# Layer-normalised block attention gated by a routed mixture of experts

A Trainium2 kernel in raw Bass, and a series of changes to it. Each change is traced through the code, then its result is given.

The kernel first folds the attention weights into constants, normalises `x` batch by batch, routes every row to an expert, and scatters the rows into `sorted_x` in expert order. A loop over expert tiles then transposes each row tile, runs two split-precision matrix products with a Gelu between them, and stores the gate to `sorted_g`. An attention loop over `B` batches of `TPB` tiles follows; Pool gathers each tile's gate, multiplies it with the attention result in `half_s`, adds `x`, and `sp` stores the sum. Each engine runs its own stream inside one `nc.Block()`, and named semaphores with running counts order every hand-over. Tensors of the expert phase are allocated on the `experts` stack, which closes before the attention buffers are allocated.

## The inputs

The reference program's inputs, by name, type and shape:

~~~text
L0_attn_x: float32 [4, 1024, 256]
L0_attn_Wq: float32 [256, 256]
L0_attn_bq: float32 [256]
L0_attn_Wk: float32 [256, 256]
L0_attn_bk: float32 [256]
L0_attn_Wv: float32 [256, 256]
L0_attn_bv: float32 [256]
L0_attn_Wo: float32 [256, 256]
L0_attn_bo: float32 [256]
L0_ffn_Wr: float32 [256, 8]
L0_ffn_br: float32 [8]
L0_ffn_W1: float32 [8, 256, 1024]
L0_ffn_b1: float32 [8, 1024]
L0_ffn_W2: float32 [8, 1024, 256]
L0_ffn_b2: float32 [8, 256]
~~~

## The kernel

This version passes the check below. Parts that the changes do not touch are left out, as marked.

~~~python
from contextlib import ExitStack
import concourse.bass as bass
from concourse import mybir
P = 128
F32 = mybir.dt.float32
F32R = mybir.dt.float32r
I32 = mybir.dt.int32
ALU = mybir.AluOpType
ACT = mybir.ActivationFunctionType
X = mybir.AxisListType.X
LN_EPS = 1e-5
BASE_THETA, K_SIGMOID, K_TANH, K_RELU = 0.5, 0.2, 0.15, 0.1
def block_attention_moe(nc, x, Wq, bq, Wk, bk, Wv, bv, Wo, bo, Wr, br, W1, b1, W2, b2, out):
    B, S, D = x.shape
    E, _, H = W1.shape
    DC = D // P
    HC = H // P
    TPB = S // P
    NT = B * TPB
    MAX_TILES = NT + E - 1
    HALF = S // 2
    SM = E + 2
    VW = D + 2
# ... lines 24 to 26 left out
    sorted_x = nc.dram_tensor("sorted_x", ((MAX_TILES + 1) * P, D), F32, kind="Internal").ap()
    sorted_g = nc.dram_tensor("sorted_g", (MAX_TILES * P, D), F32, kind="Internal").ap()
    with ExitStack() as ctx:
        def sb(name, shape, dt=F32):
            return ctx.enter_context(nc.sbuf_tensor(name, shape, dt))
        def sem(name):
            return ctx.enter_context(nc.semaphore(name))
        ps = ctx.enter_context(nc.psum_tensor("ps", [P, 8, 512], F32))
        ident = sb("ident", [P, P])
        before = sb("before", [P, P])
        ones = sb("ones", [P, P])
        zeros = sb("zeros", [P, D])
        bias_rows = sb("bias_rows", [E * HC + 3 * DC, P])
        bias_cols = sb("bias_cols", [P, E * HC + 3 * DC])
        BQ, BK, BV = E * HC, E * HC + DC, E * HC + 2 * DC
        bo_row = sb("bo_row", [1, D])
        br_all = sb("br_all", [P, E])
        b2_all = sb("b2_all", [P, E * D])
        kappa = sb("kappa", [P, 1])
        r_col = sb("r_col", [P, DC])
        attn_const = sb("attn_const", [P, D])
        M_hi, M_lo = sb("M_hi", [P, DC, D], F32R), sb("M_lo", [P, DC, D], F32R)
        G_hi, G_lo = sb("G_hi", [P, DC, D], F32R), sb("G_lo", [P, DC, D], F32R)
# ... lines 50 to 57 left out
        rstd = sb("rstd", [P, TPB])
        logits = sb("logits", [P, E, NT])
        c_all = sb("c_all", [P, NT])
        slot_i = sb("slot_i", [P, NT], I32)
        first_tile = sb("first_tile", [P, E + 1], I32)
        qkvo_in, small_in, b2_in = sem("qkvo_in"), sem("small_in"), sem("b2_in")
        x_in = [sem(f"x_in{b}") for b in range(B)]
        x_ready = sem("x_ready")
        masks_ready, pool_step = sem("masks_ready"), sem("pool_step")
        dve_step = sem("dve_step")
        const_pe, const_act, const_dve = sem("const_pe"), sem("const_act"), sem("const_dve")
        zeros_ready, fill_done, tail_filled = sem("zeros_ready"), sem("fill_done"), sem("tail_filled")
        passed = sem("passed")
        var_ready, std_ready, ln_step = sem("var_ready"), sem("std_ready"), sem("ln_step")
        xn_ready, xn_kept = sem("xn_ready"), sem("xn_kept")
        lnT_done, lnT_hi, lnT_lo = sem("lnT_done"), sem("lnT_hi"), sem("lnT_lo")
        logits_done, logits_kept = sem("logits_done"), sem("logits_kept")
        onehot_ready, counts_done = sem("onehot_ready"), sem("counts_done")
        slots_ready, scattered = sem("slots_ready"), sem("scattered")
        w1_in, w2_in, w_split = sem("w1_in"), sem("w2_in"), sem("w_split")
        row_in, rowT_done, rowT_hi, rowT_ready = (sem("row_in"), sem("rowT_done"), sem("rowT_hi"),
                                                  sem("rowT_ready"))
        hid_done, gelu_done, hid_hi, hid_ready = (sem("hid_done"), sem("gelu_done"),
                                                  sem("hid_hi"), sem("hid_ready"))
        y_done, y_biased, y_tanh, g_ready, g_stored = (sem("y_done"), sem("y_biased"),
# ... lines 83 to 111 left out
        with ExitStack() as experts:
            def ex(name, shape, dt=F32):
                return experts.enter_context(nc.sbuf_tensor(name, shape, dt))
# ... lines 115 to 120 left out
            rowT_h, rowT_l = ex("rowT_h", [P, DC, P], F32R), ex("rowT_l", [P, DC, P], F32R)
            hid = ex("hid", [P, HC, P])
            hid_h, hid_l = ex("hid_h", [P, HC, P], F32R), ex("hid_l", [P, HC, P], F32R)
            y_sb, y_t, g_sb = ex("y_sb", [P, D]), ex("y_t", [P, D]), ex("g_sb", [P, D])
        u_hi, u_lo = sb("u_hi", [P, DC, S], F32R), sb("u_lo", [P, DC, S], F32R)
        v_hi, v_lo = sb("v_hi", [P, TPB, VW], F32R), sb("v_lo", [P, TPB, VW], F32R)
        theta = sb("theta", [P, 2, S])
        tanh_s = sb("tanh_s", [P, S])
        relu_s = sb("relu_s", [P, S])
        neg_max = sb("neg_max", [P, 2, 2])
        pT_hi, pT_lo = sb("pT_hi", [P, TPB, P], F32R), sb("pT_lo", [P, TPB, P], F32R)
        c_cur = sb("c_cur", [P, 2, TPB])
        rden = sb("rden", [P, 2])
        half_s = sb("half_s", [P, 2, D])
        g_tile = sb("g_tile", [P, 2, D])
        x_tile = sb("x_tile", [P, 2, D])
        slot_cur = sb("slot_cur", [P, 2], I32)
        block = ctx.enter_context(nc.Block())
        b1_rows = b1.rearrange("e (c p) -> (e c) p", p=P)
        chunked = lambda w: w.rearrange("(c p) n -> p c n", p=P)
        S_BANK, PT_BANK, O_BANK = 0, 4, 6
        GROUPS = [(0, 4), (4, 6), (6, 8)]
        NG = len(GROUPS)
        HID_BANKS = [0, 1, 2, 3, 5, 7]
        HB = len(HID_BANKS)
        def hid_ps(j):
            return ps[:, HID_BANKS[j % HB], (j // HB) * P:(j // HB + 1) * P]
        JT, JU, JV = 4, 4, TPB
        JOBS = JT + JU + JV
        KA = K_SIGMOID / 2
        KT, KR = K_TANH / KA, K_RELU / KA
        def wait_apart(engine, semaphore, value):
            engine.wait_ge(semaphore, value)
            engine.sem_inc(passed, 1)
        @block.sync
        def _(sp):
            for b in range(B):
                sp.dma_start(xn_all[:, b * TPB:(b + 1) * TPB, :],
                             x_rows[b * S:(b + 1) * S, :].rearrange("(i p) d -> p i d", p=P)
                             ).then_inc(x_in[b], 16)
            sp.wait_ge(zeros_ready, 1)
            sp.dma_start(sorted_x.rearrange("(i p) d -> p i d", p=P),
                         zeros[:, :].rearrange("p (a d) -> p a d", a=1)
                         .to_broadcast([P, MAX_TILES + 1, D])).then_inc(fill_done, 16)
            sp.dma_start(sorted_g[NT * P:, :].rearrange("(i p) d -> p i d", p=P),
                         zeros[:, :].rearrange("p (a d) -> p a d", a=1)
                         .to_broadcast([P, MAX_TILES - NT, D])).then_inc(tail_filled, 16)
            sp.wait_ge(tail_filled, 16)
            sp.sem_inc(g_stored, 16)
            for b in range(B):
                sp.wait_ge(x_in[b], 16)
                sp.sem_inc(x_ready, 1)
            sp.wait_ge(scattered, 16 * NT)
            sp.wait_ge(slots_ready, 1)
            sp.dma_start(row[:, :], sorted_x[0:P, :]).then_inc(row_in, 16)
            with sp.Fori(0, E) as e:
                t0 = sp.value_load(first_tile[0:1, bass.ds(e, 1)], min_val=0, max_val=MAX_TILES - 1)
                t1 = sp.value_load(first_tile[0:1, bass.ds(e + 1, 1)], min_val=1, max_val=MAX_TILES)
                with sp.Fori(t0, t1) as t:
                    sp.wait_ge(rowT_done, t + 1)
                    sp.dma_start(row[:, :], sorted_x[bass.ds(t * P + P, P), :]).then_inc(row_in, 16)
                    sp.wait_ge(g_ready, t + 1)
                    sp.dma_start(sorted_g[bass.ds(t * P, P), :], g_sb[:, :]).then_inc(g_stored, 16)
            sp.wait_ge(xn_kept, B + 1)
            sp.dma_start(xn_cur[:, :, :], xn_all[:, 0:TPB, :]).then_inc(cur_in, 16)
            for j in range(2):
                sp.dma_start(x_tile[:, j, :], x_rows[j * P:(j + 1) * P, :]).then_inc(xt_in[j], 16)
            def batch(b, last):
                if not last:
                    sp.wait_ge(prep_done, b * JOBS + JT)
                    sp.dma_start(xn_cur[:, :, :], xn_all[:, bass.ds(b * TPB + TPB, TPB), :]
                                 ).then_inc(cur_in, 16)
                for j in range(TPB):
                    sp.wait_ge(out_ready, b * TPB + j + 1)
                    sp.dma_start(out_rows[bass.ds(b * S + j * P, P), :], g_tile[:, j % 2, :]
                                 ).then_inc(out_sent[j % 2], 16)
                    if not (last and j + 2 >= TPB):
                        sp.dma_start(x_tile[:, j % 2, :], x_rows[bass.ds(b * S + (j + 2) * P, P), :]
                                     ).then_inc(xt_in[j % 2], 16)
            with sp.Fori(0, B - 1) as b:
                batch(b, False)
            batch(B - 1, True)
            for j in range(2):
                sp.wait_ge(out_sent[j], 16 * NT // 2)
        @block.gpsimd
        def _(pool):
            nc.gpsimd.memset(zeros[:, :], 0.0).then_inc(zeros_ready, 1)
            nc.gpsimd.memset(ident[:, :], 0.0).then_inc(pool_step, 1)
            nc.gpsimd.memset(before[:, :], 1.0).then_inc(pool_step, 1)
            pool.wait_ge(pool_step, 2)
            nc.gpsimd.affine_select(out=ident[:, :], in_=ident[:, :], compare_op=ALU.not_equal, fill=1.0,
                                    base=0, pattern=[[-1, P]], channel_multiplier=1).then_inc(masks_ready, 1)
            nc.gpsimd.affine_select(out=before[:, :], in_=before[:, :], compare_op=ALU.is_gt, fill=0.0,
                                    base=0, pattern=[[1, P]], channel_multiplier=-1).then_inc(masks_ready, 1)
            nc.gpsimd.iota(expert_id[:, :, :], pattern=[[1, E], [0, NT]], base=0, channel_multiplier=0,
                           allow_small_or_imprecise_dtypes=True).then_inc(masks_ready, 1)
            pool.sem_inc(xn_kept, 1)
            with pool.Fori(0, B) as b:
                wait_apart(pool, xn_ready, b + 1)
                nc.gpsimd.tensor_copy(xn_all[:, bass.ds(b * TPB, TPB), :], xn_cur[:, :, :]).then_inc(xn_kept, 1)
            pool.wait_ge(fill_done, 16)
            pool.wait_ge(slots_ready, 1)
            pool.wait_ge(xn_kept, B + 1)
            for i in range(NT):
                pool.indirect_dma_start(sorted_x, bass.IndirectOffsetOnAxis(ap=slot_i[:, i:i + 1], axis=0),
                                        xn_all[:, i, :], None).then_inc(scattered, 16)
            def load_weights(e):
                pool.dma_start(w1_raw[:, :, :], W1[bass.ds(e, 1)].rearrange(
                    "a (c p) n -> p (a c) n", p=P)).then_inc(w1_in, 16)
                pool.dma_start(w2_raw[:, :, :], W2[bass.ds(e, 1)].rearrange(
                    "a (c p) n -> p (a c) n", p=P)).then_inc(w2_in, 16)
            def split_weights(e, par):
                wait_apart(pool, w1_in, e * 16 + 16)
                nc.gpsimd.tensor_copy(w1_hi[par][:, :, :], w1_raw[:, :, :]).then_inc(w_split, 1)
                pool.wait_ge(w_split, e * 4 + 1)
                nc.gpsimd.tensor_tensor(w1_lo[par][:, :, :], w1_raw[:, :, :],
                                        w1_hi[par][:, :, :].bitcast(F32), ALU.subtract).then_inc(w_split, 1)
                wait_apart(pool, w2_in, e * 16 + 16)
                nc.gpsimd.tensor_copy(w2_hi[par][:, :, :], w2_raw[:, :, :]).then_inc(w_split, 1)
                pool.wait_ge(w_split, e * 4 + 3)
                nc.gpsimd.tensor_tensor(w2_lo[par][:, :, :], w2_raw[:, :, :],
                                        w2_hi[par][:, :, :].bitcast(F32), ALU.subtract).then_inc(w_split, 1)
            for e in range(2):
                if e:
                    pool.wait_ge(w_split, e * 4)
                load_weights(e)
                split_weights(e, e)
            with pool.Fori(1, E // 2) as pair:
                for par in range(2):
                    e = pair * 2 + par
                    pool.wait_ge(w_split, e * 4)
                    load_weights(e)
                    tiles = pool.value_load(first_tile[0:1, bass.ds(e - 1, 1)], min_val=1, max_val=MAX_TILES)
                    pool.wait_ge(y_done, tiles)
                    split_weights(e, par)
            total = pool.value_load(first_tile[0:1, E:E + 1], min_val=E, max_val=MAX_TILES)
            pool.wait_ge(g_stored, total * 16 + 16)
            def gather(n, par):
                nc.gpsimd.tensor_copy(slot_cur[:, par:par + 1], slot_i[:, bass.ds(n, 1)]).then_inc(slot_ready, 1)
                wait_apart(pool, slot_ready, n + 1)
                pool.indirect_dma_start(g_tile[:, par, :], None, sorted_g,
                                        bass.IndirectOffsetOnAxis(ap=slot_cur[:, par:par + 1], axis=0)
                                        ).then_inc(g_in[par], 16)
            for n in range(2):
                gather(n, n)
            pool.sem_inc(scaled, 2)
            def batch(b, last):
                for j in range(TPB):
                    n, par = b * TPB + j, j % 2
                    turn = b * (TPB // 2) + j // 2 + 1
                    pool.wait_ge(half_s_ready, n + 1)
                    pool.wait_ge(g_in[par], turn * 16)
                    nc.gpsimd.tensor_tensor(g_tile[:, par, :], half_s[:, par, :], g_tile[:, par, :],
                                            ALU.mult).then_inc(scaled, 1)
                    pool.wait_ge(scaled, n + 3)
                    pool.wait_ge(xt_in[par], turn * 16)
                    nc.gpsimd.tensor_tensor(g_tile[:, par, :], g_tile[:, par, :], x_tile[:, par, :],
                                            ALU.add).then_inc(out_ready, 1)
                    if not (last and j + 2 >= TPB):
                        pool.wait_ge(out_sent[par], turn * 16)
                        gather(n + 2, par)
            with pool.Fori(0, B - 1) as b:
                batch(b, False)
            batch(B - 1, True)
        @block.scalar
        def _(act):
            for dst, src in ((wq_raw, Wq), (wk_raw, Wk), (wv_raw, Wv), (wo_raw, Wo)):
                act.dma_start(dst[:, :, 0:D], chunked(src)).then_inc(qkvo_in, 16)
            act.dma_start(bias_rows[0:E * HC, :], b1_rows).then_inc(small_in, 16)
            for first, src in ((BQ, bq), (BK, bk), (BV, bv)):
                act.dma_start(bias_rows[first:first + DC, :], src.rearrange("(c p) -> c p", p=P)).then_inc(small_in, 16)
            act.dma_start(bo_row[:, :], bo.rearrange("(a d) -> a d", a=1)).then_inc(small_in, 16)
            act.dma_start(br_all[:, :], br.rearrange("(a e) -> a e", a=1).to_broadcast([P, E])).then_inc(small_in, 16)
            act.dma_start(small_w[:, :, 0:E], chunked(Wr)).then_inc(small_in, 16)
            act.dma_start(b2_all[:, :], b2.rearrange("e (a d) -> a (e d)", a=1).to_broadcast([P, E * D])
                          ).then_inc(b2_in, 16)
            act.wait_ge(const_pe, 3)
            for m in range(DC):
                nc.scalar.activation(M_hi[:, m, :], ps[:, 2 + m, 0:D], ACT.Copy)
            nc.scalar.activation(G_hi[:, :, :], ps[:, 5, :].rearrange("p (m d) -> p m d", m=DC), ACT.Copy
                                 ).then_inc(const_act, 1)
            with act.Fori(0, B) as b:
                act.wait_ge(var_ready, b + 1)
                nc.scalar.activation(std[:, :], std[:, :], ACT.Sqrt).then_inc(std_ready, 1)
                for q in range(4):
                    act.wait_ge(lnT_done, b * 4 + q + 1)
                    nc.scalar.activation(xnT_hi[:, q // 2, (q % 2) * HALF:(q % 2 + 1) * HALF], ps[:, q, :],
                                         ACT.Copy).then_inc(lnT_hi, 1)
            def row_high(t):
                act.wait_ge(rowT_done, t + 1)
                nc.scalar.activation(rowT_h[:, :, :], ps[:, 4, 0:D].rearrange("p (c n) -> p c n", c=DC), ACT.Copy
                                     ).then_inc(rowT_hi, 1)
            act.wait_ge(slots_ready, 1)
            row_high(0)
            with act.Fori(0, E) as e:
                t0 = act.value_load(first_tile[0:1, bass.ds(e, 1)], min_val=0, max_val=MAX_TILES - 1)
                t1 = act.value_load(first_tile[0:1, bass.ds(e + 1, 1)], min_val=1, max_val=MAX_TILES)
                with act.Fori(t0, t1) as t:
                    for j in range(HC):
                        act.wait_ge(hid_done, t * HC + j + 1)
                        nc.scalar.activation(hid[:, j, :], hid_ps(j), ACT.Gelu,
                                             bias=bias_cols[:, bass.ds(e * HC + j, 1)]).then_inc(gelu_done, 1)
                    row_high(t + 1)
                    act.wait_ge(y_biased, t + 1)
                    nc.scalar.activation(y_t[:, :], y_sb[:, :], ACT.Tanh, scale=0.5).then_inc(y_tanh, 1)
            def high(n_batch, jobs):
                for q in jobs:
                    act.wait_ge(prep_done, n_batch * JOBS + q + 1)
                    if q < JT:
                        nc.scalar.activation(xnT_hi[:, q // 2, (q % 2) * HALF:(q % 2 + 1) * HALF], ps[:, q % 2, :],
                                             ACT.Copy).then_inc(prep_hi, 1)
                    elif q < JT + JU:
                        m, h = divmod(q - JT, 2)
                        nc.scalar.activation(u_hi[:, m, h * HALF:(h + 1) * HALF], ps[:, q % 2, :], ACT.Identity,
                                             bias=r_col[:, m:m + 1]).then_inc(prep_hi, 1)
                    else:
                        nc.scalar.activation(v_hi[:, q - JT - JU, 0:D], ps[:, q % 2, 0:D], ACT.Copy
                                             ).then_inc(prep_hi, 1)
            def tanhs(n, j, h):
                bank, cols = ps[:, S_BANK + 2 * (j % 2) + h, :], slice(h * HALF, (h + 1) * HALF)
                act.wait_ge(scores_done, n * 2 + h + 1)
                nc.scalar.activation(theta[:, j % 2, cols], bank, ACT.Tanh, bias=c_cur[:, 1, j:j + 1], scale=0.5)
                nc.scalar.activation(tanh_s[:, cols], bank, ACT.Tanh, bias=c_cur[:, 0, j:j + 1])
            def relu(j, h):
                nc.scalar.activation(relu_s[:, h * HALF:(h + 1) * HALF], ps[:, S_BANK + 2 * (j % 2) + h, :], ACT.Relu,
                                     bias=c_cur[:, 0, j:j + 1], scale=KR).then_inc(acts_done, 1)
            def exps(n, j):
                act.wait_ge(theta_done, n + 1)
                for h in range(2):
                    part = theta[:, j % 2, h * HALF:(h + 1) * HALF]
                    nc.scalar.activation(part, part, ACT.Exp, bias=neg_max[:, j % 2, 1:2], scale=-1.0
                                         ).then_inc(exp_done, 1)
            assert KR == 1.0
            def first_tile_acts(nb):
                act.wait_ge(c_ready, nb + 1)
                for h in range(2):
                    tanhs(nb * TPB, 0, h)
                    relu(0, h)
            def batch(b, last):
                for j in range(TPB):
                    n = b * TPB + j
                    if j + 1 < TPB:
                        tanhs(n + 1, j + 1, 0)
                    elif not last:
                        high(b + 1, range(0, JT))
                    act.wait_ge(pT_done, n * 2 + 2)
                    nc.scalar.activation(pT_hi[:, TPB // 2:, :], ps[:, PT_BANK + 1, :].rearrange(
                        "p (c n) -> p c n", n=P), ACT.Copy).then_inc(pT_hi1, 1)
                    if j + 1 < TPB:
                        relu(j + 1, 0)
                        tanhs(n + 1, j + 1, 1)
                        relu(j + 1, 1)
                        exps(n + 1, j + 1)
                    elif not last:
                        high(b + 1, range(JT, JOBS))
                        first_tile_acts(b + 1)
                        exps(n + 1, 0)
# ... lines 378 to 384 left out
        def _(pe):
            mm = nc.tensor.matmul
            def product(dst, a_hi, a_lo, b_hi, b_lo, first, last):
                mm(dst, a_hi, b_hi, start=first, stop=False)
                mm(dst, a_hi, b_lo, start=False, stop=False)
                return mm(dst, a_lo, b_hi, start=False, stop=last)
            pe.wait_ge(masks_ready, 1)
            pe.wait_ge(small_in, 16 * 7)
            nr = E * HC + 3 * DC
            nc.tensor.transpose(ps[:, 0, 0:nr], bias_rows[:, :], ident[0:nr, 0:nr]).then_inc(const_pe, 1)
            pe.wait_ge(qkvo_in, 16 * 4)
            for ec in range(DC):
                for fc in range(DC):
                    last = nc.tensor.transpose(ps[:, 1, ec * D + fc * P:ec * D + (fc + 1) * P],
                                               wo_raw[:, fc, ec * P:(ec + 1) * P], ident[:, :])
            last.then_inc(const_pe, 1)
            pe.wait_ge(const_dve, 1)
            for m in range(DC):
                for ec in range(DC):
# ... lines 404 to 418 left out
            mm(ps[:, 6, 0:D], ones[0:1, :], bo_row[:, :], start=False, stop=True).then_inc(const_pe, 1)
            pe.wait_ge(const_dve, 2)
            with pe.Fori(0, B) as b:
                pe.wait_ge(xn_ready, b + 1)
                for q in range(4):
                    k, i0 = q // 2, (q % 2) * 4
# ... lines 425 to 427 left out
                    last.then_inc(lnT_done, 1)
                pe.wait_ge(lnT_lo, b * 4 + 4)
                for i in range(TPB):
                    for k in range(DC):
# ... lines 432 to 434 left out
                last.then_inc(logits_done, 1)
            pe.wait_ge(onehot_ready, 1)
            pe.wait_ge(masks_ready, 3)
            oh = onehot[:, :, :].rearrange("p e i -> p (e i)")
            mm(ps[:, 5, 0:E * NT], before[:, :], oh, start=True, stop=True)
            mm(ps[:, 6, 0:E * NT], ones[:, :], oh, start=True, stop=True).then_inc(counts_done, 1)
            def turn_row(t):
                pe.wait_ge(row_in, t * 16 + 16)
                for k in range(DC):
                    last = nc.tensor.transpose(ps[:, 4, k * P:(k + 1) * P], row[:, k * P:(k + 1) * P], ident[:, :])
                last.then_inc(rowT_done, 1)
            pe.wait_ge(slots_ready, 1)
            turn_row(0)
            with pe.Fori(0, E // 2) as pair:
                for par in range(2):
                    e = pair * 2 + par
                    t0 = pe.value_load(first_tile[0:1, bass.ds(e, 1)], min_val=0, max_val=MAX_TILES - 1)
                    t1 = pe.value_load(first_tile[0:1, bass.ds(e + 1, 1)], min_val=1, max_val=MAX_TILES)
                    with pe.Fori(t0, t1) as t:
                        pe.wait_ge(w_split, e * 4 + 4)
                        pe.wait_ge(rowT_ready, t + 1)
                        for j in range(HC):
                            if j >= HB:
                                pe.wait_ge(gelu_done, t * HC + j - HB + 1)
                            for k in range(DC):
                                cols = slice(j * P, (j + 1) * P)
                                last = product(hid_ps(j),
                                               w1_hi[par][:, k, cols], w1_lo[par][:, k, cols],
                                               rowT_h[:, k, :], rowT_l[:, k, :], k == 0, k == DC - 1)
                            last.then_inc(hid_done, 1)
                        turn_row(t + 1)
                        for g, (j0, j1) in enumerate(GROUPS):
                            pe.wait_ge(hid_ready, t * NG + g + 1)
                            for j in range(j0, j1):
                                last = product(ps[:, 6, 0:D], hid_h[:, j, :], hid_l[:, j, :],
                                               w2_hi[par][:, j, :], w2_lo[par][:, j, :], j == 0, j == HC - 1)
                        last.then_inc(y_done, 1)
            def prepare(nb, jobs):
                for q in jobs:
                    if q == 0:
                        pe.wait_ge(cur_in, nb * 16 + 16)
                    if q >= 2:
                        pe.wait_ge(prep_ready, nb * JOBS + (max(q - 1, JT) if q >= JT else q - 1))
                    bank = ps[:, S_BANK + q % 2, :]
                    if q < JT:
# ... lines 480 to 496 left out
            def scores(n, j, h):
                for k in range(DC):
                    rows, cols = slice(j * P, (j + 1) * P), slice(h * HALF, (h + 1) * HALF)
                    last = product(ps[:, S_BANK + 2 * (j % 2) + h, :], u_hi[:, k, rows], u_lo[:, k, rows],
                                   xnT_hi[:, k, cols], xnT_lo[:, k, cols], k == 0, k == DC - 1)
                last.then_inc(scores_done, 1)
            def first_scores(nb):
                pe.wait_ge(prep_ready, nb * JOBS + JOBS)
                for h in range(2):
                    scores(nb * TPB, 0, h)
            def batch(b, last_batch):
                for j in range(TPB):
                    n = b * TPB + j
                    if j + 1 < TPB:
                        scores(n + 1, j + 1, 0)
                    elif not last_batch:
                        prepare(b + 1, range(0, JT))
                    for h in range(2):
                        pe.wait_ge(exp_done, n * 2 + h + 1)
                        for i in range(4):
                            last = nc.tensor.transpose(
                                ps[:, PT_BANK + h, i * P:(i + 1) * P],
                                theta[:, j % 2, h * HALF + i * P:h * HALF + (i + 1) * P], ident[:, :])
                        last.then_inc(pT_done, 1)
                    if j + 1 < TPB:
                        scores(n + 1, j + 1, 1)
                    elif not last_batch:
                        prepare(b + 1, range(JT, JT + JU))
                    for i in range(TPB):
                        if i % 4 == 0:
                            pe.wait_ge(pT_ready, n * 2 + i // 4 + 1)
                        last = product(ps[:, O_BANK + j % 2, 0:VW], pT_hi[:, i, :], pT_lo[:, i, :],
                                       v_hi[:, i, :], v_lo[:, i, :], i == 0, i == TPB - 1)
                    last.then_inc(pv_done, 1)
                if not last_batch:
                    prepare(b + 1, range(JT + JU, JOBS))
                    first_scores(b + 1)
# ... lines 534 to 539 left out
        def _(dve):
            v = nc.vector
            steps = [0]
            def step(ins):
                steps[0] += 1
                ins.then_inc(dve_step, 1)
                dve.wait_ge(dve_step, steps[0])
# ... lines 547 to 557 left out
            dve.wait_ge(const_pe, 2)
            v.tensor_copy(woT[:, :, :], ps[:, 1, :].rearrange("p (c f) -> p c f", c=DC)).then_inc(const_dve, 1)
            dve.wait_ge(const_pe, 3)
            dve.wait_ge(const_act, 1)
# ... lines 562 to 571 left out
            v.tensor_tensor(G_lo[:, :, :], ps[:, 5, :].rearrange("p (m d) -> p m d", m=DC),
                            G_hi[:, :, :].bitcast(F32), ALU.subtract).then_inc(const_dve, 1)
            LN_STEPS = 3
            with dve.Fori(0, B) as b:
                dve.wait_ge(x_ready, b + 1)
                for i in range(TPB):
                    last = v.bn_stats(stats[:, i, :], xn_all[:, bass.ds(b * TPB + i, 1), :])
                last.then_inc(ln_step, 1)
                wait_apart(dve, ln_step, b * LN_STEPS + 1)
                for i in range(TPB):
                    last = v.bn_aggr(mean_var[:, i, :], stats[:, i, :])
                last.then_inc(ln_step, 1)
                dve.wait_ge(ln_step, b * LN_STEPS + 2)
                v.tensor_scalar(std[:, :], mean_var[:, :, 1], LN_EPS, None, ALU.add).then_inc(var_ready, 1)
                dve.wait_ge(std_ready, b + 1)
                v.reciprocal(rstd[:, :], std[:, :]).then_inc(ln_step, 1)
                dve.wait_ge(ln_step, b * LN_STEPS + 3)
                dve.wait_ge(xn_kept, b + 1)
                for i in range(TPB):
                    last = v.tensor_scalar(xn_cur[:, i, :], xn_all[:, bass.ds(b * TPB + i, 1), :],
                                           mean_var[:, i, 0:1], rstd[:, i:i + 1], ALU.subtract, ALU.mult)
                last.then_inc(xn_ready, 1)
                for q in range(4):
                    cols = slice((q % 2) * HALF, (q % 2 + 1) * HALF)
# ... lines 596 to 604 left out
            dve.wait_ge(logits_kept, B)
            dve.wait_ge(masks_ready, 3)
            by_token = lambda a: a[:, :, :].rearrange("p e i -> p i e")
            over_experts = lambda a: a[:, :].rearrange("p (a i) -> p a i", a=1).to_broadcast([P, E, NT])
# ... lines 609 to 633 left out
            step(v.tensor_reduce(slot_f[:, :], by_token(running), X, ALU.add))
            v.tensor_copy(slot_i[:, :], slot_f[:, :]).then_inc(slots_ready, 1)
            dve.wait_ge(slots_ready, 1)
            def row_low(t):
                dve.wait_ge(rowT_hi, t + 1)
                v.tensor_tensor(rowT_l[:, :, :], ps[:, 4, 0:D].rearrange("p (c n) -> p c n", c=DC),
                                rowT_h[:, :, :].bitcast(F32), ALU.subtract).then_inc(rowT_ready, 1)
            dve.wait_ge(b2_in, 16)
            row_low(0)
            with dve.Fori(0, E) as e:
                t0 = dve.value_load(first_tile[0:1, bass.ds(e, 1)], min_val=0, max_val=MAX_TILES - 1)
                t1 = dve.value_load(first_tile[0:1, bass.ds(e + 1, 1)], min_val=1, max_val=MAX_TILES)
                with dve.Fori(t0, t1) as t:
                    for g, (j0, j1) in enumerate(GROUPS):
                        dve.wait_ge(gelu_done, t * HC + j1)
                        v.tensor_copy(hid_h[:, j0:j1, :], hid[:, j0:j1, :]).then_inc(hid_hi, 1)
                        dve.wait_ge(hid_hi, t * NG + g + 1)
# ... lines 651 to 656 left out
                    dve.wait_ge(y_tanh, t + 1)
                    dve.wait_ge(g_stored, t * 16 + 16)
                    v.scalar_tensor_tensor(g_sb[:, :], y_t[:, :], 1.0, y_sb[:, :], ALU.add, ALU.mult
                                           ).then_inc(g_ready, 1)
# ... lines 661 to 677 left out
            def batch_c(nb):
                v.tensor_copy(c_cur[:, 0, :], c_all[:, bass.ds(nb * TPB, TPB)])
                v.tensor_scalar(c_cur[:, 1, :], c_all[:, bass.ds(nb * TPB, TPB)], 0.5, None, ALU.mult
                                ).then_inc(c_ready, 1)
            def thetas(n, j):
                for h in range(2):
                    cols = slice(h * HALF, (h + 1) * HALF)
                    part = theta[:, j % 2, cols]
                    dve.wait_ge(acts_done, n * 2 + h + 1)
                    v.scalar_tensor_tensor(part, tanh_s[:, cols], KT, part, ALU.mult, ALU.add).then_inc(mixed, 1)
                    wait_apart(dve, mixed, n * 3 + 2 * h + 1)
                    least = neg_max[:, j % 2, h:h + 1]
                    ins = v.tensor_tensor_reduce(out=part, in0=part, in1=relu_s[:, cols], scale=-KA,
                                                 scalar=3.0e38 if h == 0 else neg_max[:, j % 2, 0:1],
                                                 op0=ALU.add, op1=ALU.min, accum_out=least)
                    ins.then_inc(mixed if h == 0 else theta_done, 1)
                    if h == 0:
                        wait_apart(dve, mixed, n * 3 + 2)
            def finish(n, j):
                dve.wait_ge(pv_done, n + 1)
                v.reciprocal(rden[:, j % 2:j % 2 + 1], ps[:, O_BANK + j % 2, D:D + 1]).then_inc(rden_ready, 1)
                dve.wait_ge(rden_ready, n + 1)
                dve.wait_ge(scaled, n + 1)
                v.scalar_tensor_tensor(half_s[:, j % 2, :], ps[:, O_BANK + j % 2, 0:D], rden[:, j % 2:j % 2 + 1], attn_const[:, :],
                                       ALU.mult, ALU.add).then_inc(half_s_ready, 1)
            def batch(b, last):
                for j in range(TPB):
                    n = b * TPB + j
                    if j == TPB - 1 and not last:
                        low(b + 1, range(0, JT))
                    dve.wait_ge(pT_done, n * 2 + 1)
                    bank = [ps[:, PT_BANK + h, :].rearrange("p (c n) -> p c n", n=P) for h in range(2)]
                    v.tensor_copy(pT_hi[:, 0:4, :], bank[0]).then_inc(pT_hi0, 1)
                    dve.wait_ge(pT_hi0, n + 1)
                    v.tensor_tensor(pT_lo[:, 0:4, :], bank[0], pT_hi[:, 0:4, :].bitcast(F32), ALU.subtract
                                    ).then_inc(pT_ready, 1)
                    dve.wait_ge(pT_hi1, n + 1)
                    v.tensor_tensor(pT_lo[:, 4:8, :], bank[1], pT_hi[:, 4:8, :].bitcast(F32), ALU.subtract
                                    ).then_inc(pT_ready, 1)
                    if j:
                        finish(n - 1, j - 1)
                    if j + 1 < TPB:
                        thetas(n + 1, j + 1)
                    elif not last:
                        low(b + 1, range(JT, JT + JU))
                finish(n, TPB - 1)
                if not last:
                    low(b + 1, range(JT + JU, JOBS))
                    batch_c(b + 1)
                    thetas(n + 1, 0)
# ... lines 728 to 736 left out
_INS = ['L0_attn_x', 'L0_attn_Wq', 'L0_attn_bq', 'L0_attn_Wk', 'L0_attn_bk', 'L0_attn_Wv', 'L0_attn_bv', 'L0_attn_Wo',
        'L0_attn_bo', 'L0_ffn_Wr', 'L0_ffn_br', 'L0_ffn_W1', 'L0_ffn_b1', 'L0_ffn_W2', 'L0_ffn_b2']
def kernel(**inputs):
# ... lines 740 to 745 left out
    for name in _INS:
        a = _np.ascontiguousarray(inputs[name])
        arrays[f"in_{name}_dram"] = a
        args.append(nc.dram_tensor(f"in_{name}_dram", a.shape, _mybir.dt.from_np(a.dtype), kind="ExternalInput").ap())
    shape = tuple(inputs['L0_attn_x'].shape)
    args.append(nc.dram_tensor("out_0_dram", shape, F32, kind="ExternalOutput").ap())
# ... lines 752 to 755 left out
~~~

## The check

Each version is built for the chip and then run in the instruction-level simulator with its race detector on. The run must end, and the outputs must be finite and agree with the reference within bounds. A version can fail by a data race (a PSUM bank conflict among them), a semaphore race, a deadlock, NaN or inf, wrong values, a read of memory that it has not written, or a refusal by the build. The simulator fills memory that was never written with NaN and refuses most reads of bytes that still belong to an earlier tile.

## Change 1, to the kernel above

This one passes the check and is taken as given; some later changes start from it.

~~~diff
--- before.py
+++ after.py
@@ -254,7 +254,7 @@
                     pool.wait_ge(y_done, tiles)
                     split_weights(e, par)
             total = pool.value_load(first_tile[0:1, E:E + 1], min_val=E, max_val=MAX_TILES)
-            pool.wait_ge(g_stored, total * 16 + 16)
+            wait_apart(pool, g_stored, total * 16 + 16)
             def gather(n, par):
                 nc.gpsimd.tensor_copy(slot_cur[:, par:par + 1], slot_i[:, bass.ds(n, 1)]).then_inc(slot_ready, 1)
                 wait_apart(pool, slot_ready, n + 1)
~~~

## Change 2, on top of change 1

~~~diff
--- before.py
+++ after.py
@@ -36,6 +36,7 @@
         before = sb("before", [P, P])
         ones = sb("ones", [P, P])
         zeros = sb("zeros", [P, D])
+        warm = sb("warm", [P, 3])
         bias_rows = sb("bias_rows", [E * HC + 3 * DC, P])
         bias_cols = sb("bias_cols", [P, E * HC + 3 * DC])
         BQ, BK, BV = E * HC, E * HC + DC, E * HC + 2 * DC
@@ -277,7 +278,7 @@
                     nc.gpsimd.tensor_tensor(g_tile[:, par, :], g_tile[:, par, :], x_tile[:, par, :],
                                             ALU.add).then_inc(out_ready, 1)
                     if not (last and j + 2 >= TPB):
-                        pool.wait_ge(out_sent[par], turn * 16)
+                        wait_apart(pool, out_sent[par], turn * 16)
                         gather(n + 2, par)
             with pool.Fori(0, B - 1) as b:
                 batch(b, False)
@@ -294,6 +295,8 @@
             act.dma_start(small_w[:, :, 0:E], chunked(Wr)).then_inc(small_in, 16)
             act.dma_start(b2_all[:, :], b2.rearrange("e (a d) -> a (e d)", a=1).to_broadcast([P, E * D])
                           ).then_inc(b2_in, 16)
+            act.wait_ge(zeros_ready, 1)
+            nc.scalar.activation(warm[:, 0:1], zeros[:, 0:1], ACT.Sqrt)
             act.wait_ge(const_pe, 3)
             for m in range(DC):
                 nc.scalar.activation(M_hi[:, m, :], ps[:, 2 + m, 0:D], ACT.Copy)
@@ -310,6 +313,7 @@
                 act.wait_ge(rowT_done, t + 1)
                 nc.scalar.activation(rowT_h[:, :, :], ps[:, 4, 0:D].rearrange("p (c n) -> p c n", c=DC), ACT.Copy
                                      ).then_inc(rowT_hi, 1)
+            nc.scalar.activation(warm[:, 1:2], zeros[:, 0:1], ACT.Gelu)
             act.wait_ge(slots_ready, 1)
             row_high(0)
             with act.Fori(0, E) as e:
@@ -450,15 +454,13 @@
                     e = pair * 2 + par
                     t0 = pe.value_load(first_tile[0:1, bass.ds(e, 1)], min_val=0, max_val=MAX_TILES - 1)
                     t1 = pe.value_load(first_tile[0:1, bass.ds(e + 1, 1)], min_val=1, max_val=MAX_TILES)
+                    pe.wait_ge(w_split, e * 4 + 4)
                     with pe.Fori(t0, t1) as t:
-                        pe.wait_ge(w_split, e * 4 + 4)
                         pe.wait_ge(rowT_ready, t + 1)
                         for j in range(HC):
-                            if j >= HB:
-                                pe.wait_ge(gelu_done, t * HC + j - HB + 1)
                             for k in range(DC):
                                 cols = slice(j * P, (j + 1) * P)
-                                last = product(hid_ps(j),
+                                last = product(ps[:, j % 4, (j // 4) * P:(j // 4 + 1) * P],
                                                w1_hi[par][:, k, cols], w1_lo[par][:, k, cols],
                                                rowT_h[:, k, :], rowT_l[:, k, :], k == 0, k == DC - 1)
                             last.then_inc(hid_done, 1)
~~~

The change adds `warm` with Sqrt and Gelu activations, uses `wait_apart` for `out_sent`, hoists the `w_split` wait, and gives the hidden-layer matmuls four banks without a `gelu_done` wait. Two things are to be checked: whether Gelu reads through `hid_ps(j)` the columns that `product` writes, and whether no matmul writes a `ps` bank that the scalar engine is reading.

`GROUPS` ends at 8, so `HC` is 8, and `HB` is 6. Gelu still reads `hid_ps(j)`: banks 0, 1, 2, 3, 5, 7 for `j` 0 to 5, then banks 0 and 1 at columns 128 to 255. `product` now writes `ps[:, j % 4, (j // 4) * P:(j // 4 + 1) * P]`: banks 0 to 3, then the same banks at columns 128 to 255. The two agree only for `j` 0 to 3. At `j` = 4 Gelu reads bank 5 while the sum lies in bank 0, which alone makes the values wrong.

The bank reuse is met earlier, at the Gelu of `j` = 0. It waits only for `hid_done` at `t * HC + 1`, posted by the last matmul of `j` = 0. PE then issues 18 matmuls for `j` 1 to 3 without a wait, and the next one, for `j` = 4, writes bank 0. No `gelu_done` wait holds it behind the Gelu that reads columns 0 to 127 of that bank on all 128 partitions. The Trainium skill's page "PSUM — Partial Sum Buffer" makes this a collision even at disjoint columns.

Verdict: it fails with a data race.

Result: the version failed with a data race.

~~~text
PsumBankConflict: PSUM bank conflict (core 0): Activation READ(ps) and the earlier PE WRITE(ps) both use PSUM bank 0, partitions 0-31, and nothing orders them: the earlier instruction is PE instruction #307 and engine Activation is only synchronized with PE instructions through #288. Two engines may not access one 2048-byte PSUM bank within the same 32-partition quadrant at the same time, reads included and whether or not their bytes overlap (here partitions 0-127 on PE and 0-127 on Activation): the bank is one single-ported RAM per partition and the hardware does not arbitrate. On trn2 the NEFF runs to completion and NRT reports TRAINIUM_NC_ERROR_TYPE_PSUM_COLLISION (NRT_EXEC_COMPLETED_WITH_ERR, code 1004), a colliding read can return corrupted data and a colliding Activation or DVE write is mostly dropped; measured for every pairing of a PE write, an Activation read or write and a DVE read or write in one block, clean across quadrants and across banks. Order the two with a semaphore wait, or put them on different banks. (neuron-cc's scheduler fences such pairs, in a pass concourse does not run; Tile serializes the accesses to each PSUM bank.)
[cut]
~~~

## Change 3, on top of change 1

~~~diff
--- before.py
+++ after.py
@@ -36,6 +36,7 @@
         before = sb("before", [P, P])
         ones = sb("ones", [P, P])
         zeros = sb("zeros", [P, D])
+        warm = sb("warm", [P, 3])
         bias_rows = sb("bias_rows", [E * HC + 3 * DC, P])
         bias_cols = sb("bias_cols", [P, E * HC + 3 * DC])
         BQ, BK, BV = E * HC, E * HC + DC, E * HC + 2 * DC
@@ -277,7 +278,7 @@
                     nc.gpsimd.tensor_tensor(g_tile[:, par, :], g_tile[:, par, :], x_tile[:, par, :],
                                             ALU.add).then_inc(out_ready, 1)
                     if not (last and j + 2 >= TPB):
-                        pool.wait_ge(out_sent[par], turn * 16)
+                        wait_apart(pool, out_sent[par], turn * 16)
                         gather(n + 2, par)
             with pool.Fori(0, B - 1) as b:
                 batch(b, False)
@@ -310,6 +311,7 @@
                 act.wait_ge(rowT_done, t + 1)
                 nc.scalar.activation(rowT_h[:, :, :], ps[:, 4, 0:D].rearrange("p (c n) -> p c n", c=DC), ACT.Copy
                                      ).then_inc(rowT_hi, 1)
+            nc.scalar.activation(warm[:, 1:2], zeros[:, 0:1], ACT.Gelu)
             act.wait_ge(slots_ready, 1)
             row_high(0)
             with act.Fori(0, E) as e:
@@ -323,6 +325,7 @@
                     row_high(t + 1)
                     act.wait_ge(y_biased, t + 1)
                     nc.scalar.activation(y_t[:, :], y_sb[:, :], ACT.Tanh, scale=0.5).then_inc(y_tanh, 1)
+            nc.scalar.activation(warm[:, 2:3], zeros[:, 0:1], ACT.Exp)
             def high(n_batch, jobs):
                 for q in jobs:
                     act.wait_ge(prep_done, n_batch * JOBS + q + 1)
~~~

The change adds a `warm` buffer, issues a Gelu and an Exp activation from `zeros` into it between phases, and puts the `out_sent` wait through `wait_apart`. Two things are to be checked: whether the memset of `zeros` is ordered before both activations on the scalar engine, and whether `gather` still refills `g_tile[:, par, :]` only after `out_sent[par]` reaches `turn * 16`.

Pool's first instruction, `nc.gpsimd.memset(zeros[:, :], 0.0)`, increments `zeros_ready`. `sp` passes `sp.wait_ge(zeros_ready, 1)` before it reaches `sp.sem_inc(x_ready, 1)`. `dve` waits for `x_ready` at `b + 1`, and raises `var_ready` behind that wait. The scalar engine waits for `var_ready` at `b + 1` in its loop over `B`, and both new activations stand after that loop. The memset has therefore completed before either reads `zeros[:, 0:1]`. They write columns 1 and 2 of `warm`, which `sb` places on `ctx` before the `experts` stack opens, so its bytes are its own throughout.

With `TPB` = 8, `turn` counts the stores of one parity up to tile `n`: 1 for tiles 0 and 1, 2 for tiles 2 and 3. Each store adds 16 to `out_sent[par]`. The next store of that parity needs Pool's add of tile `n + 2`, which comes after this `gather`, so `turn * 16` is the full count. `wait_apart` makes that wait before its `sem_inc`, and `gather` issues its DMA behind both.

Verdict: it passes the check.

Result: the version passed the check.

## Change 4, to the kernel above

~~~diff
--- before.py
+++ after.py
@@ -67,7 +67,6 @@
         dve_step = sem("dve_step")
         const_pe, const_act, const_dve = sem("const_pe"), sem("const_act"), sem("const_dve")
         zeros_ready, fill_done, tail_filled = sem("zeros_ready"), sem("fill_done"), sem("tail_filled")
-        passed = sem("passed")
         var_ready, std_ready, ln_step = sem("var_ready"), sem("std_ready"), sem("ln_step")
         xn_ready, xn_kept = sem("xn_ready"), sem("xn_kept")
         lnT_done, lnT_hi, lnT_lo = sem("lnT_done"), sem("lnT_hi"), sem("lnT_lo")
@@ -149,9 +148,6 @@
         JOBS = JT + JU + JV
         KA = K_SIGMOID / 2
         KT, KR = K_TANH / KA, K_RELU / KA
-        def wait_apart(engine, semaphore, value):
-            engine.wait_ge(semaphore, value)
-            engine.sem_inc(passed, 1)
         @block.sync
         def _(sp):
             for b in range(B):
@@ -216,7 +212,8 @@
                            allow_small_or_imprecise_dtypes=True).then_inc(masks_ready, 1)
             pool.sem_inc(xn_kept, 1)
             with pool.Fori(0, B) as b:
-                wait_apart(pool, xn_ready, b + 1)
+                pool.wait_ge(xn_ready, b + 1)
+                pool.wait_ge(masks_ready, 3)
                 nc.gpsimd.tensor_copy(xn_all[:, bass.ds(b * TPB, TPB), :], xn_cur[:, :, :]).then_inc(xn_kept, 1)
             pool.wait_ge(fill_done, 16)
             pool.wait_ge(slots_ready, 1)
@@ -230,12 +227,14 @@
                 pool.dma_start(w2_raw[:, :, :], W2[bass.ds(e, 1)].rearrange(
                     "a (c p) n -> p (a c) n", p=P)).then_inc(w2_in, 16)
             def split_weights(e, par):
-                wait_apart(pool, w1_in, e * 16 + 16)
+                pool.wait_ge(w1_in, e * 16 + 16)
+                pool.wait_ge(slots_ready, 1)
                 nc.gpsimd.tensor_copy(w1_hi[par][:, :, :], w1_raw[:, :, :]).then_inc(w_split, 1)
                 pool.wait_ge(w_split, e * 4 + 1)
                 nc.gpsimd.tensor_tensor(w1_lo[par][:, :, :], w1_raw[:, :, :],
                                         w1_hi[par][:, :, :].bitcast(F32), ALU.subtract).then_inc(w_split, 1)
-                wait_apart(pool, w2_in, e * 16 + 16)
+                pool.wait_ge(w2_in, e * 16 + 16)
+                pool.wait_ge(slots_ready, 1)
                 nc.gpsimd.tensor_copy(w2_hi[par][:, :, :], w2_raw[:, :, :]).then_inc(w_split, 1)
                 pool.wait_ge(w_split, e * 4 + 3)
                 nc.gpsimd.tensor_tensor(w2_lo[par][:, :, :], w2_raw[:, :, :],
@@ -256,8 +255,10 @@
             total = pool.value_load(first_tile[0:1, E:E + 1], min_val=E, max_val=MAX_TILES)
             pool.wait_ge(g_stored, total * 16 + 16)
             def gather(n, par):
+                pool.wait_ge(slots_ready, 1)
                 nc.gpsimd.tensor_copy(slot_cur[:, par:par + 1], slot_i[:, bass.ds(n, 1)]).then_inc(slot_ready, 1)
-                wait_apart(pool, slot_ready, n + 1)
+                pool.wait_ge(slot_ready, n + 1)
+                pool.wait_ge(slots_ready, 1)
                 pool.indirect_dma_start(g_tile[:, par, :], None, sorted_g,
                                         bass.IndirectOffsetOnAxis(ap=slot_cur[:, par:par + 1], axis=0)
                                         ).then_inc(g_in[par], 16)
@@ -577,7 +578,8 @@
                 for i in range(TPB):
                     last = v.bn_stats(stats[:, i, :], xn_all[:, bass.ds(b * TPB + i, 1), :])
                 last.then_inc(ln_step, 1)
-                wait_apart(dve, ln_step, b * LN_STEPS + 1)
+                dve.wait_ge(ln_step, b * LN_STEPS + 1)
+                dve.wait_ge(const_dve, 2)
                 for i in range(TPB):
                     last = v.bn_aggr(mean_var[:, i, :], stats[:, i, :])
                 last.then_inc(ln_step, 1)
@@ -685,14 +687,16 @@
                     part = theta[:, j % 2, cols]
                     dve.wait_ge(acts_done, n * 2 + h + 1)
                     v.scalar_tensor_tensor(part, tanh_s[:, cols], KT, part, ALU.mult, ALU.add).then_inc(mixed, 1)
-                    wait_apart(dve, mixed, n * 3 + 2 * h + 1)
+                    dve.wait_ge(mixed, n * 3 + 2 * h + 1)
+                    dve.wait_ge(slots_ready, 1)
                     least = neg_max[:, j % 2, h:h + 1]
                     ins = v.tensor_tensor_reduce(out=part, in0=part, in1=relu_s[:, cols], scale=-KA,
                                                  scalar=3.0e38 if h == 0 else neg_max[:, j % 2, 0:1],
                                                  op0=ALU.add, op1=ALU.min, accum_out=least)
                     ins.then_inc(mixed if h == 0 else theta_done, 1)
                     if h == 0:
-                        wait_apart(dve, mixed, n * 3 + 2)
+                        dve.wait_ge(mixed, n * 3 + 2)
+                        dve.wait_ge(slots_ready, 1)
             def finish(n, j):
                 dve.wait_ge(pv_done, n + 1)
                 v.reciprocal(rden[:, j % 2:j % 2 + 1], ps[:, O_BANK + j % 2, D:D + 1]).then_inc(rden_ready, 1)
~~~

The change removes `passed` and `wait_apart`, and puts in their place plain waits, each followed by a second wait on `masks_ready`, `slots_ready` or `const_dve`. Two things are to be checked: whether every second wait names a value that is reached without depending on the instructions behind it, and whether the `slot_ready` wait still holds the indirect DMA until `slot_cur` is written.

`masks_ready` is raised by two `affine_select` instructions and the `iota`, all ahead of the loop over `B` on Pool, and they wait only on `pool_step`, which two earlier memsets raise. The Pool waits on `slots_ready` in `split_weights` and `gather` stand behind `pool.wait_ge(slots_ready, 1)` ahead of the scatter; those in `thetas` stand behind `dve.wait_ge(slots_ready, 1)`. That value is already reached there. `const_dve` gains 1 from the copy into `woT` and 1 from the subtract into `G_lo`, both ahead of the layer-norm loop on `dve`. No second wait depends on an instruction behind it, so none can close a circle.

In `gather(n, par)` each copy into `slot_cur` adds 1 to `slot_ready`, and the calls run in order for `n` = 0, 1, 2 and on. The copy for `n` is number `n + 1`, so `pool.wait_ge(slot_ready, n + 1)` needs its completion. The wait on `slots_ready` that follows adds a condition and removes none. Pool's sequencer holds both before it dispatches the indirect DMA, so the DMA reads a written `slot_cur`.

Verdict: it passes the check.

Result: the version passed the check.

## Change 5, on top of change 3

~~~diff
--- before.py
+++ after.py
@@ -295,6 +295,8 @@
             act.dma_start(small_w[:, :, 0:E], chunked(Wr)).then_inc(small_in, 16)
             act.dma_start(b2_all[:, :], b2.rearrange("e (a d) -> a (e d)", a=1).to_broadcast([P, E * D])
                           ).then_inc(b2_in, 16)
+            act.wait_ge(zeros_ready, 1)
+            nc.scalar.activation(warm[:, 0:1], zeros[:, 0:1], ACT.Sqrt)
             act.wait_ge(const_pe, 3)
             for m in range(DC):
                 nc.scalar.activation(M_hi[:, m, :], ps[:, 2 + m, 0:D], ACT.Copy)
@@ -453,8 +455,8 @@
                     e = pair * 2 + par
                     t0 = pe.value_load(first_tile[0:1, bass.ds(e, 1)], min_val=0, max_val=MAX_TILES - 1)
                     t1 = pe.value_load(first_tile[0:1, bass.ds(e + 1, 1)], min_val=1, max_val=MAX_TILES)
+                    pe.wait_ge(w_split, e * 4 + 4)
                     with pe.Fori(t0, t1) as t:
-                        pe.wait_ge(w_split, e * 4 + 4)
                         pe.wait_ge(rowT_ready, t + 1)
                         for j in range(HC):
                             if j >= HB:
@@ -580,7 +582,7 @@
                 for i in range(TPB):
                     last = v.bn_stats(stats[:, i, :], xn_all[:, bass.ds(b * TPB + i, 1), :])
                 last.then_inc(ln_step, 1)
-                wait_apart(dve, ln_step, b * LN_STEPS + 1)
+                dve.wait_ge(ln_step, b * LN_STEPS + 1)
                 for i in range(TPB):
                     last = v.bn_aggr(mean_var[:, i, :], stats[:, i, :])
                 last.then_inc(ln_step, 1)
~~~

The change adds a Sqrt activation into `warm` after a `zeros_ready` wait, moves the `w_split` wait ahead of the per-tile loop, and makes the first `ln_step` wait plain. Two things are to be checked: whether one `w_split` wait per expert covers every tile's weight reads, and whether the plain `ln_step` wait holds `bn_aggr` until all of the batch's `bn_stats` results have landed.

`split_weights` adds four to `w_split` per expert, and Pool passes `pool.wait_ge(w_split, e * 4)` before loading expert `e` for every `e` above 0. So `e * 4 + 4` needs all four results of expert `e`. PE now waits for it once, ahead of `pe.Fori(t0, t1)`, and every tile's reads follow in PE's stream. The buffers stay intact meanwhile: the next split into the same `par`, for expert `e + 2`, waits for `y_done` at `first_tile` entry `e + 1`, where expert `e`'s tiles end.

`ln_step` gains three per batch: the last `bn_stats`, the last `bn_aggr` and the `reciprocal`. The previous batch passed its wait at `+ 3`, so `b * LN_STEPS + 1` needs this batch's last `bn_stats`. The Trainium skill's page "VectorE: DVE Perf Modes" ends a stale read by a semaphore wait. The last result has the wait, and the seven before it come from earlier `bn_stats` in the same engine's stream, so the wait covers them too. The dropped `sem_inc` came after the wait. The Sqrt reads `zeros` behind its own wait on `zeros_ready`.

Verdict: it passes the check.

Result: the version passed the check.

## Change 6, on top of change 3

~~~diff
--- before.py
+++ after.py
@@ -36,7 +36,6 @@
         before = sb("before", [P, P])
         ones = sb("ones", [P, P])
         zeros = sb("zeros", [P, D])
-        warm = sb("warm", [P, 3])
         bias_rows = sb("bias_rows", [E * HC + 3 * DC, P])
         bias_cols = sb("bias_cols", [P, E * HC + 3 * DC])
         BQ, BK, BV = E * HC, E * HC + DC, E * HC + 2 * DC
@@ -131,6 +130,7 @@
         neg_max = sb("neg_max", [P, 2, 2])
         pT_hi, pT_lo = sb("pT_hi", [P, TPB, P], F32R), sb("pT_lo", [P, TPB, P], F32R)
         c_cur = sb("c_cur", [P, 2, TPB])
+        warm = sb("warm", [P, 3])
         rden = sb("rden", [P, 2])
         half_s = sb("half_s", [P, 2, D])
         g_tile = sb("g_tile", [P, 2, D])
@@ -295,6 +295,8 @@
             act.dma_start(small_w[:, :, 0:E], chunked(Wr)).then_inc(small_in, 16)
             act.dma_start(b2_all[:, :], b2.rearrange("e (a d) -> a (e d)", a=1).to_broadcast([P, E * D])
                           ).then_inc(b2_in, 16)
+            act.wait_ge(zeros_ready, 1)
+            nc.scalar.activation(warm[:, 0:1], zeros[:, 0:1], ACT.Sqrt)
             act.wait_ge(const_pe, 3)
             for m in range(DC):
                 nc.scalar.activation(M_hi[:, m, :], ps[:, 2 + m, 0:D], ACT.Copy)
~~~

The allocation of `warm` moves to a place between `c_cur` and `rden`, and a Sqrt activation into it is added after a `zeros_ready` wait. Two things are to be checked: whether the bytes of `warm` belong to no tensor of an earlier phase still in use when each activation writes them, and whether `zeros` is written before the Sqrt reads it.

`warm` is now allocated after the `with ExitStack() as experts` block has closed, so it comes out of the bytes that block gave back. From `u_hi` to `c_cur` the tensors ahead of it take 57,552 bytes per partition. The expert phase's weights, `w1_raw`, `w2_raw` and the eight buffers that Pool fills in `split_weights`, take 8 KiB each, 80 KiB in all; with their allocations in the lines left out ahead of `rowT_h`, that depth falls among them. The expert phase is still to come when the Gelu writes `warm[:, 1:2]`.

That Gelu stands after the scalar engine's loop over `B`, whose last increment is `lnT_hi`, and carries no `then_inc`. Pool reaches its first writes of all ten buffers through `fill_done`, `slots_ready`, `xn_kept`, `w1_in`, `w_split` and `w2_in`. None of these needs a scalar-engine increment from behind the Gelu; the next one, `rowT_hi`, is not among them. One of these writes and the Gelu hit the same bytes in no order, and a late Gelu would damage a weight.

The other place holds: `act.wait_ge(zeros_ready, 1)` stands directly ahead of the Sqrt, and the memset of `zeros` raises that semaphore.

Verdict: it fails with a data race.

Result: the version failed with a data race.

~~~text
RaceCondition: Single-core race (core 0)
WRITE(w2_hi0) without proper synchronization with prior op WRITE(warm) which is Activation instruction #37, but this WRITE is only synchronized with Activation instructions through #36.
Prior Instruction I-894 : ACT Activation out=[dt.float32@warm_set+1:[[3, 128], [1, 1]]] in=[dt.float32@zeros_set:[[256, 128], [1, 1]], 0, 1, 0] func=ActivationFunctionType.Gelu 
Current Instruction I-421 :  PL TensorCopy out=[dt.float32r@w2_hi0_set:[[2048, 128], [1, 2048]]] in=[dt.float32@w2_raw_set:[[2048, 128], [1, 2048]]]  update:S[w_split]++1
~~~

## Change 7, on top of change 3

~~~diff
--- before.py
+++ after.py
@@ -271,14 +271,14 @@
                     turn = b * (TPB // 2) + j // 2 + 1
                     pool.wait_ge(half_s_ready, n + 1)
                     pool.wait_ge(g_in[par], turn * 16)
-                    nc.gpsimd.tensor_tensor(g_tile[:, par, :], half_s[:, par, :], g_tile[:, par, :],
+                    nc.gpsimd.tensor_tensor(half_s[:, par, :], half_s[:, par, :], g_tile[:, par, :],
                                             ALU.mult).then_inc(scaled, 1)
-                    pool.wait_ge(scaled, n + 3)
+                    pool.wait_ge(scaled, n + 1)
                     pool.wait_ge(xt_in[par], turn * 16)
-                    nc.gpsimd.tensor_tensor(g_tile[:, par, :], g_tile[:, par, :], x_tile[:, par, :],
+                    nc.gpsimd.tensor_tensor(g_tile[:, par, :], half_s[:, par, :], x_tile[:, par, :],
                                             ALU.add).then_inc(out_ready, 1)
                     if not (last and j + 2 >= TPB):
-                        wait_apart(pool, out_sent[par], turn * 16)
+                        pool.wait_ge(out_sent[par], turn * 16)
                         gather(n + 2, par)
             with pool.Fori(0, B - 1) as b:
                 batch(b, False)
~~~

The multiply by the gate now writes `half_s` instead of `g_tile`, the add reads `half_s`, and the waits on `scaled` and `out_sent` change. Two things are to be checked: whether `scaled` reaching `n + 1` shows that the multiply of tile `n` has finished, and whether the `scaled` wait in `finish` keeps `half_s[:, j % 2, :]` intact until the add has read it.

`pool.sem_inc(scaled, 2)` puts `scaled` at 2 before the first tile, and each multiply adds 1, so the multiply of tile `n` brings it to `n + 3`. The wait in front of the add now asks for `n + 1`. At tile 0 that is 1, already exceeded by the preset, so the add may read `half_s[:, par, :]` while the multiply is still writing it. Completion does not hold back the next Pool instruction, as the Trainium skill's "GPSIMD Engine Reference" says. Its measured stale reads are across cores, whereas here core *k* keeps its own 16 partitions; the race detector nevertheless requires the completion wait.

In `finish`, `dve.wait_ge(scaled, n + 1)` proves the multiplies up to tile `n - 2`. That sufficed while the multiply was the last reader of `half_s`. The add of tile `n - 2` now reads it later and raises only `out_ready`, so `dve` can overwrite the slot under it. That second fault needs tile 2 at least; the unordered read of the multiply's result comes first, at tile 0.

Verdict: it fails with a data race.

Result: the version failed with a data race.

~~~text
RaceCondition: Single-core race (core 0)
READ(half_s) without proper synchronization with prior op WRITE(half_s) which is Pool instruction #100, but this READ is only synchronized with Pool instructions through #98.
Prior Instruction I-575 :  PL TensorTensor wait:S[g_in0]>=R[Pool_tmp_572] out=[dt.float32@half_s_set:[[512, 128], [1, 256]]] in=[dt.float32@half_s_set:[[512, 128], [1, 256]], dt.float32@g_tile_set:[[512, 128], [1, 256]]] op=AluOpType.mult  update:S[scaled]++1
Current Instruction I-578 :  PL TensorTensor wait:S[xt_in0]>=R[Pool_tmp_572] out=[dt.float32@g_tile_set:[[512, 128], [1, 256]]] in=[dt.float32@half_s_set:[[512, 128], [1, 256]], dt.float32@x_tile_set:[[512, 128], [1, 256]]] op=AluOpType.add  update:S[out_ready]++1
~~~
